# A change to a kernel

A Trainium2 kernel in raw Bass. Each change is traced through the code before it is run; then its result is given, and at the end why.

## The inputs

From the reference program:

~~~python
kernel_name = 'mk_cond_seq_d4_seqx_r8_f69d2c'
~~~

The reference program's inputs, by name, type and shape:

~~~text
x: float32 [64, 32, 128]
condB_safetyscore: float32 [64]
itok_B_6_14: int32 [64]
itok_B_0_7: int32 [64]
condB_theta: float32 [64]
condB_phi: float32 [64]
L0_cond_U: float32 [128, 32]
L0_cond_V: float32 [128, 32]
L0_cond_safety_bias: float32 [128]
L0_cond_gate_w1: float32 [32, 128]
L0_cond_gate_b1: float32 [32]
L0_cond_gate_w2: float32 [1, 32]
L0_cond_gate_b2: float32 [1]
L0_cond_resp_w: float32 [128, 32]
L0_cond_resp_b: float32 [128]
L1_cond_ln_g: float32 [128]
L1_cond_ln_b: float32 [128]
L1_cond_subj_emb: float32 [32, 64]
L1_cond_hyp_w1: float32 [64, 128]
L1_cond_hyp_b1: float32 [128]
L1_cond_hyp_w2: float32 [128, 128]
L1_cond_hyp_b2: float32 [128]
L1_cond_sty_w1: float32 [128, 64]
L1_cond_sty_b1: float32 [64]
L1_cond_sty_w2: float32 [64, 256]
L1_cond_sty_b2: float32 [256]
L1_cond_router_w: float32 [128, 8]
L1_cond_exp_w1: float32 [8, 128, 512]
L1_cond_exp_b1: float32 [8, 512]
L1_cond_exp_w2: float32 [8, 512, 128]
L1_cond_exp_b2: float32 [8, 128]
L2_cond_Wi: float32 [8, 128, 512]
L2_cond_bi: float32 [8, 512]
L2_cond_Wo: float32 [8, 512, 128]
L2_cond_bo: float32 [8, 128]
L2_cond_gamma: float32 [8, 128]
L2_cond_beta: float32 [8, 128]
~~~

## The kernel

This version passes the check below. Parts that the changes do not touch are left out, as marked.

~~~python
import concourse.bass as bass
from concourse import mybir
from contextlib import ExitStack
F32, BF16, I32 = mybir.dt.float32, mybir.dt.bfloat16, mybir.dt.int32
ALU, ACT, AX = mybir.AluOpType, mybir.ActivationFunctionType, mybir.AxisListType
P = 128
D = 128
NS, T = 64, 32
NT = NS * T
TILES = NT // P
SPT = P // T
GT = 4
GROUPS = TILES // GT
# ... lines 14 to 19 stand in the diff
SUBJ, SE, SH = 32, 64, 128
NB1 = 2 * TILES + E - 1
NB2 = (NS + E * (SPT - 1)) // SPT
NLAG = 4
LAG = 3
RING = 4
XW = D + 12
C_SLOT, C_GATE, C_COS, C_SIN = D, D + 2, D + 4, D + 8
EPS_GS, EPS_LN, EPS_T, EPS_SP, EPS_L2 = 1e-8, 1e-5, 1e-8, 1e-8, 1e-12
PI = 3.141592653589793
PI2_HI, PI2_LO = 6.28125, 2 * PI - 6.28125
ROUND = 12582912.0
def cond_seq_kernel(nc, x, score, ids1, ids2, theta, phi, U, V, safety_bias, gate_w1, gate_b1, gate_w2,
# ... lines 33 to 36 left out
    with ctx:
        def sb(name, shape, dt=F32):
            return ctx.enter_context(nc.sbuf_tensor(name, shape, dt))
        def sem(name):
            return ctx.enter_context(nc.semaphore(name))
        w2 = sb("w2", [P, E, FC, D])
        wo = sb("wo", [P, E, FC, D])
        brow = sb("brow", [E, 2, FF])
        bexp1 = sb("bexp1", [E, NB1])
        bexp2 = sb("bexp2", [E, NB2])
        bh1 = sb("bh1", [P, FC, NB1])
        bh2 = sb("bh2", [P, FC, NB2])
        b2blk = sb("b2blk", [P, RING, D])
# ... lines 50 to 56 stand in the diff
        c_gb1, c_gw2, c_lng, c_lnb, c_hb1, c_hb2, c_sb1, c_sg, c_sbt = range(9)
        biasrow = sb("biasrow", [1, 2, D])
        gb2 = sb("gb2", [NS, 1])
        emb = sb("emb", [SUBJ, SE])
        hw1 = sb("hw1", [SE, SH])
        hw2 = sb("hw2", [SH, SH])
# ... lines 63 to 65 left out
        smp = sb("smp", [NS, 3])
        id1 = sb("id1", [SUBJ, NS], I32)
        id2 = sb("id2", [NS, 1], I32)
        ident = sb("ident", [P, P])
        tri = sb("tri", [P, P], BF16)
        ones = sb("ones", [P, P], BF16)
# ... lines 72 to 74 left out
        smod = sb("smod", [NS, SPT, T])
        smodi = sb("smodi", [NS, 1], I32)
        smodf = sb("smodf", [NS, 1])
        qio = sb("qiota", [NS, SPT, T])
        io128 = sb("io128", [P, P], BF16)
# ... lines 80 to 83 left out
        pidx = sb("pidx", [P, 1])
        pmod = sb("pmod", [P, 1])
        pmodi = sb("pmodi", [P, 1], I32)
        pidxi = sb("pidxi", [P, 1], I32)
        mhalf = sb("mhalf", [P, 16])
        iob = sb("iob", [P, NB1])
        bstep = sb("bstep", [P, TILES])
        sstep = sb("sstep", [P, TILES])
        big = sb("big", [P, 4 * NT])
        tiles_of = lambda a: a.rearrange("p (i d) -> p i d", d=D)
        X = tiles_of(big[:, 0:NT])
# ... lines 95 to 103 left out
        sid = sb("sid", [SUBJ, NS])
        idf = sb("idf", [SUBJ, NS])
        gw1T = sb("gw1T", [D, R])
        rwT = sb("rwT", [R, D])
# ... lines 108 to 111 left out
        hyp2T = sb("hyp2T", [SH, NS])
        styT = sb("styT", [SH // 2, NS])
        graw = sb("graw", [D, NS])
        gabs = sb("gabs", [D, NS])
        gexp = sb("gexp", [D, NS])
        gln = sb("gln", [D, NS])
# ... lines 118 to 129 stand in the diff
        zden = sb("zden", [NS, 2])
        zsig = sb("zsig", [NS, 2])
        stren = sb("stren", [NS, 1])
        strtile = sb("strtile", [NS, TILES])
        strT = sb("strT", [P, TILES])
        bst = sb("bst", [P, TILES, 6])
# ... lines 136 to 141 left out
        both = rt("both", BF16)
# ... lines 143 to 162 left out
        id2f = sb("id2f", [NS, 1])
        a2 = sb("a2", [NS, E], BF16)
        a2f = sb("a2f", [NS, E])
        cnt2 = sb("cnt2", [P, E])
        cmp2 = sb("cmp2", [P, E, TILES])
        nb2, cb2, cbe2 = (sb(n, [P, E]) for n in ("nb2", "cb2", "cbe2"))
        slot2, slot2e = sb("slot2", [NS, 1]), sb("slot2e", [NS, E])
        io88 = sb("io88", [NS, SPT, NB2])
        oh88 = sb("oh88", [NS, SPT, NB2])
        tokv = sb("tokv", [NS, T])
        sback = sb("sback", [NS, 1])
        cmpb2 = sb("cmpb2", [P, NB2, E])
        bex2f = sb("bex2f", [P, NB2])
        bex2i = sb("bex2i", [P, NB2], I32)
        map2 = sb("map2", [P, NB2], I32)
        samp = sb("samp", [1, NB2 * SPT], I32)
        ang = sb("ang", [NS, 4])
        angk, angr, angw, trig = (sb(n, [NS, 4]) for n in ("angk", "angr", "angw", "trig"))
# ... lines 181 to 192 left out
        ve2, rs2 = (sb(n, [P, RING]) for n in ("ve2", "rs2"))
        yn = sb("yn", [P, 2, D])
        yb = sb("yb", [P, D])
        yc = sb("yc", [P, D])
        ysn = sb("ysn", [P, D])
        yo = sb("yo", [P, RING, D])
# ... lines 199 to 210 stand in the diff
                 (col[0:SH // 2, c_sb1:c_sb1 + 1], vec(sty_b1)),
# ... lines 212 to 233 stand in the diff
         map_ps, map_ready, a2_ready, rank2_ps, oh88_ready, map2_ps, map2_ready, ang_ready, trig_ready,
# ... lines 235 to 249 stand in the diff
        eg_ready = [sem(f"eg_ready{i}") for i in range(RING)]
        w1_ready = [sem(f"w1_ready{i}") for i in range(RING)]
        b2_ready = [sem(f"b2_ready{i}") for i in range(RING)]
        wi_ready = [sem(f"wi_ready{i}") for i in range(RING)]
        yo_stored = [sem(f"yo_stored{i}") for i in range(RING)]
        block = ctx.enter_context(nc.Block())
# ... lines 256 to 262 left out
        def samples_out(eng, name, j, r, places_):
# ... lines 264 to 266 left out
            for sample, q in zip(samples, places_):
                eng.dma_start(out[bass.ds(sample, 1), :, :].rearrange("s t d -> (s t) d"),
                              yo[q * T:(q + 1) * T, r, :], bounds_check="skip_entire_dma").then_inc(yo_stored[r], 16)
        def over_tokens(g):
            return hT[:, g * GW:(g + 1) * GW].rearrange("p (s t) -> p s t", t=T), slice(g * SPG, (g + 1) * SPG)
        def spread(t, ss):
# ... lines 273 to 280 stand in the diff
            sp.dma_start(w2[:], exp_w2.rearrange("e (c p) d -> p e c d", p=P)).then_inc(ld_w2, 16)
            for dst, src in ROWS:
                sp.dma_start(dst, src).then_inc(ld_rows, 16)
            sp.dma_start(wo[:], Wo.rearrange("e (c p) d -> p e c d", p=P)).then_inc(ld_wo, 16)
            sp.wait_ge(x1_ready, GROUPS)
            sp.dma_start(xdram[:, 0:D].rearrange("(i p) d -> p i d", p=P), x1r[:, :, 0:D]).then_inc(x_stored, 16)
            for g in range(GROUPS):
                sp.wait_ge(hrow_sb, g + 1)
                sp.dma_start(hdram[g * GW:(g + 1) * GW, :].rearrange("(i p) d -> p i d", p=P),
                             g128(hrow, g)).then_inc(h_stored, 16)
            def weights1(b, r):
                e = sp.value_load(bexi[0:1, b:b + 1], min_val=0, max_val=E - 1)
                if b >= RING:
                    sp.wait_ge(up_ps, b - RING + 1)
                sp.dma_start(ws[:, r, :], exp_w1[bass.ds(e, 1), :, :].rearrange("e d f -> (e d) f")).then_inc(w1_ready[r], 16)
                if b >= RING:
                    sp.wait_ge(es_ready, b - RING + 1)
                sp.dma_start(b2blk[:, r, :],
                             exp_b2[bass.ds(e, 1), :].rearrange("e d -> (e d)").partition_broadcast(P)).then_inc(b2_ready[r], 16)
            def store(b, r):
                sp.wait_ge(es_ready, b + 1)
                sp.dma_start(edram[b * P:(b + 1) * P, :], es[:, r % 2, :]).then_inc(es_stored[r % 2], 16)
# ... lines 303 to 306 left out
            sp.wait_ge(places, 1)
            for b in range(RING):
                weights1(b, b)
            sp.wait_ge(x_row_ready, 1)
            sp.dma_start(xdram[:, D:XW].rearrange("(i p) d -> p i d", p=P), x1r[:, :, D:XW]).then_inc(x_stored, 16)
# ... lines 312 to 314 left out
            for j in range(RING):
                e = sp.value_load(bex2i[0:1, j:j + 1], min_val=0, max_val=E - 1)
                sp.wait_ge(up_ps, max(range(j, NB1, RING)) + 1)
                sp.dma_start(ws[:, j, :], up_weights2(e)).then_inc(wi_ready[j], 16)
            blocks(NB2, out_of_block)
            for u in range(RING):
                sp.wait_ge(yo_stored[u], 16 * SPT * len(range(u, NB2, RING)))
        @block.gpsimd
        def _(pool):
            count = [0]
            def const(ins):
# ... lines 326 to 332 stand in the diff
                                     pattern=[[-1, P]], channel_multiplier=1))
            const(pool.memset(mean4[:], 1.0 / T))
            const(pool.affine_select(out=mean4[:], in_=mean4[:], compare_op=ALU.is_ge, fill=0.0, base=0,
                                     pattern=[[-T, SPT]], channel_multiplier=1))
            const(pool.affine_select(out=mean4[:], in_=mean4[:], compare_op=ALU.is_ge, fill=0.0, base=T - 1,
                                     pattern=[[T, SPT]], channel_multiplier=-1))
            const(pool.memset(tri[:], 1.0))
            const(pool.affine_select(out=tri[:], in_=tri[:], compare_op=ALU.is_gt, fill=0.0, base=0,
                                     pattern=[[1, P]], channel_multiplier=-1))
            const(pool.memset(onesrow[:], 1.0))
            const(pool.memset(tmask[:], 1.0))
            const(pool.affine_select(out=tmask[:], in_=tmask[:], compare_op=ALU.is_ge, fill=0.0, base=0,
                                     pattern=[[-SPT, TILES]], channel_multiplier=1))
            const(pool.affine_select(out=tmask[:], in_=tmask[:], compare_op=ALU.is_ge, fill=0.0, base=SPT - 1,
                                     pattern=[[SPT, TILES]], channel_multiplier=-1))
            const(pool.memset(mhalf[:], -0.5))
            const(pool.memset(ones8[:], 1.0))
            const(pool.memset(segm[:], 1.0))
            const(pool.memset(segm[:, :, 0:1], 0.0))
            for dst, pattern, base, mult in IOTAS:
# ... lines 353 to 358 stand in the diff
                pool.tensor_tensor(h, h, spread(tmean, ss), ALU.subtract).then_inc(centred_even, 1)
            for g in range(GROUPS):
                pool.wait_ge(nmr_ready, g + 1)
                for t in range(g * GT + GT // 2, (g + 1) * GT):
                    last = pool.tensor_scalar(h0[:, t, :], x1r[:, t, 0:D], rstd[:, t:t + 1], nmr[:, t:t + 1], ALU.mult, ALU.add)
                last.then_inc(h0B_ready, 1)
            for g in range(0, GROUPS, 2):
                centre(g)
            for g in range(GROUPS - 1):
                h, ss = over_tokens(g)
                pool.wait_ge(h_scaled, g + 1)
                pool.tensor_tensor(h, h, spread(betaT, ss), ALU.add).then_inc(h_ready, 1)
            pool.wait_ge(slp_ready, 1)
            for n in range(POOL_OH):
                pool.tensor_scalar(ohp[:, n, :], io128[:], slp[:, n // 2, n % 2:n % 2 + 1], None, ALU.is_equal).then_inc(ohp_pool, 1)
            pool.wait_ge(eqb_ready, 1)
            pool.tensor_scalar(tokb[:, :, 1, :], eqb[:], pidx[:], 0.0, ALU.mult, ALU.add).then_inc(tok_ready, 1)
            pool.wait_ge(h_stored, 16 * GROUPS)
            pool.wait_ge(map_ready, 1)
            def power(i):
                two = slice(2 * i % RING, 2 * i % RING + 2)
# ... lines 380 to 382 left out
                pool.tensor_tensor(rs2[:, two], ve2[:, two], mhalf[:, 0:2], ALU.pow).then_inc(rs2_ready, 2)
            def gather_x(j):
                if j == 0:
                    pool.wait_ge(x_stored, 32)
                    pool.wait_ge(map2_ready, 1)
                if j >= 2:
                    pool.wait_ge(xg_ready[j % 2], 16 * (j // 2))
                pool.indirect_dma_start(
                    out=xg[:, j, :], out_offset=None, in_=xdram,
                    in_offset=bass.IndirectOffsetOnAxis(ap=map2[:, j:j + 1], axis=0)).then_inc(xg_ready[j % 2], 16)
# ... lines 393 to 421 left out
        def _(act):
            def token_std(g):
                ss = slice(g * SPG, (g + 1) * SPG)
                act.wait_ge(tvar_ready, g + 1)
                act.activation(trs[:, ss], tve[:, ss], ACT.Sqrt).then_inc(tstd_ready, 1)
            def square(g):
                cols = slice(g * GW, (g + 1) * GW)
                act.wait_ge(centred_odd if g % 2 else centred_even, g // 2 + 1)
                act.activation(sq[:, cols], hT[:, cols], ACT.Square).then_inc(sq_ready, 1)
# ... lines 431 to 436 left out
            def gain(g):
                act.wait_ge(h0T_ps, g + 1)
                act.activation(hT[:, g * GW:(g + 1) * GW], ps[(4, 7)[g % 2]][:], ACT.Identity,
                               bias=col[:, c_lnb:c_lnb + 1], scale=col[:, c_lng:c_lng + 1]).then_inc(hT_raw, 1)
            def side(n):
                if n < TILES:
                    act.wait_ge(xt_ps, n + 1)
                    act.activation(xT[:, n * P:(n + 1) * P], ps[1 + n % 2][:, 0:P], ACT.Copy).then_inc(xt_sb, 1)
                    return
                n -= TILES
                act.wait_ge(side_ps, n + 1)
                if n == 0:
# ... lines 449 to 457 stand in the diff
                    act.activation(zs[:, 1:2], smp[:, 0:1], ACT.Copy)
                    last = act.activation(hypT[:], ps[6][:, NS:2 * NS], ACT.Relu, bias=col[:, c_hb1:c_hb1 + 1])
                elif n == 3:
                    last = act.activation(hyp2T[:], ps[5][:, 0:NS], ACT.Identity, bias=col[:, c_hb2:c_hb2 + 1])
                elif n == 4:
                    last = act.activation(styT[:], ps[6][0:SH // 2, 0:NS], ACT.Relu, bias=col[0:SH // 2, c_sb1:c_sb1 + 1])
                else:
                    act.activation(graw[:], ps[5][:, 0:NS], ACT.Identity, bias=col[:, c_sg:c_sg + 1])
                    act.activation(gabs[:], ps[5][:, 0:NS], ACT.Abs, bias=col[:, c_sg:c_sg + 1])
# ... lines 467 to 484 stand in the diff
            act.wait_ge(act_own, 1)
            act.activation(gln[:], gexp[:], ACT.Ln, bias=1.0).then_inc(style_exp, 1)
            for g in range(GROUPS):
                act.wait_ge(var_ready, g + 1)
                act.activation(g128(rs, g), g128(ve, g), ACT.Sqrt).then_inc(std_ready, 1)
# ... lines 490 to 503 left out
            act.wait_ge(ang_ready, 1)
            act.activation(trig[:], angw[:], ACT.Sin).then_inc(trig_ready, 1)
            for g in range(GROUPS):
                act.wait_ge(hrow_ps, g + 1)
                act.activation(g128(hrow, g), ps[4 + g % 2][:].rearrange("p (i d) -> p i d", d=D),
                               ACT.Copy).then_inc(hrow_sb, 1)
            expert2 = []
            def hidden(b, r):
# ... lines 512 to 515 left out
                for c in range(FC // 2):
                    last = act.activation(hid[:, u, c, :], ps[2 + u][:, c * P:(c + 1) * P], ACT.Relu,
                                          bias=bh1[:, c, b:b + 1])
# ... lines 519 to 533 left out
            def hidden2(j, r):
# ... lines 535 to 538 left out
                for c in range(FC):
                    last = act.activation(hid[:, u, c, :], ps[2 + 2 * (c // 2) + u][:, c % 2 * P:(c % 2 + 1) * P], ACT.Gelu,
                                          bias=bh2[:, c, j:j + 1])
# ... lines 542 to 544 left out
            def norm2(n, rn):
# ... lines 546 to 549 left out
                act.activation(yn[:, rn % 2, :], rr[:, rn, :], ACT.Copy, scale=rs2[:, rn:rn + 1]).then_inc(yn_ready, 1)
# ... lines 551 to 564 left out
        def _(pe):
            mm = pe.matmul
            def side(n):
                if n < TILES:
                    if n >= 2:
                        pe.wait_ge(xt_sb, n - 1)
                    pe.transpose(ps[1 + n % 2][:, 0:P], X[:, n, :], ident[:]).then_inc(xt_ps, 1)
                    m = mm(ps[3][:, n * SPT:(n + 1) * SPT], X[:, n, :], mean4[:], start=True, stop=True)
                    if n == TILES - 1:
                        m.then_inc(pooled_ps, 1)
                    return
                n -= TILES
                if n:
                    pe.wait_ge(side_sb, n)
# ... lines 579 to 588 stand in the diff
                    last = mm(ps[6][:, NS:2 * NS], hw1[:], seT[:], start=True, stop=True)
                elif n == 3:
                    last = mm(ps[5][:, 0:NS], hw2[:], hypT[:], start=True, stop=True)
                elif n == 4:
                    last = mm(ps[6][0:SH // 2, 0:NS], sw1[:], hyp2T[:], start=True, stop=True)
                else:
                    mm(ps[5][:, 0:NS], sw2[:, 0:D], styT[:], start=True, stop=True)
                    last = mm(ps[5][:, NS:2 * NS], sw2[:, D:2 * D], styT[:], start=True, stop=True)
                last.then_inc(side_ps, 1)
# ... lines 598 to 646 stand in the diff
                    t = g * GT + j
                    last = mm(bank[:, j * D:(j + 1) * D], xT[:, t * P:(t + 1) * P], M[:], start=False, stop=(j == GT - 1))
                last.then_inc(resp_ps, 1)
            for g in range(GROUPS):
                pe.wait_ge(h0A_ready, g + 1)
# ... lines 652 to 677 left out
            mm(ps[3][:, P:2 * P], ones[:], both[:].rearrange("p i e -> p (i e)"), start=True, stop=True).then_inc(rank_ps, 1)
            pe.wait_ge(ld_rows, 16 * N_ROWS)
# ... lines 680 to 736 left out
            def rows_T2(j, r):
# ... lines 738 to 740 left out
                pe.transpose(ps[r % 2][:, 0:P], x2[:, r % RING, :], ident[:]).then_inc(xT2_ps, 1)
# ... lines 742 to 763 left out
            pe.wait_ge(ld_wo, 16)
# ... lines 765 to 768 left out
            blocks(NB2, step2)
        @block.vector
        def _(dve):
            count = [0]
            def link(ins):
# ... lines 774 to 791 stand in the diff
                link(dve.tensor_reduce(n[:], cmp[:], AX.X, ALU.add))
                link(dve.tensor_tensor_scan(upto[:], ones8[:], n[:], 0.0, ALU.mult, ALU.add))
                link(dve.tensor_tensor(before[:], upto[:], n[:], ALU.subtract))
            def expert_of_block(cmp, upto, asfloat, asint, n):
                link(dve.tensor_tensor(cmp[:], iob[:, 0:n].unsqueeze(2).to_broadcast([P, n, E]),
# ... lines 797 to 863 stand in the diff
            dve.wait_ge(style_exp, 1)
            link(dve.tensor_scalar_max(gpos[:], graw[:], 0.0))
            link(dve.scalar_tensor_tensor(gammaT[:], gpos[:], EPS_SP, gln[:], ALU.add, ALU.add))
            def x1_of(g):
                dve.wait_ge(resp_ps, g + 1)
# ... lines 869 to 881 left out
            def shift_of(g):
                dve.wait_ge(std_ready, g + 1)
                link(dve.reciprocal(g128(rstd, g), g128(rs, g)))
                dve.scalar_tensor_tensor(g128(nmr, g), g128(mv, g)[:, :, 0], -1.0, g128(rstd, g), ALU.mult,
                                         ALU.mult).then_inc(nmr_ready, 1)
# ... lines 887 to 891 left out
            for g in range(GROUPS):
# ... lines 893 to 895 left out
                if g % 2 == 0:
                    dve.tensor_scalar_mul(tmean[:, ss], tsum[:, ss], 1.0 / T).then_inc(tmean_ready, 1)
                else:
                    dve.scalar_tensor_tensor(h, spread(tsum, ss), -1.0 / T, h, ALU.mult, ALU.add).then_inc(centred_odd, 1)
            for g in range(GROUPS):
# ... lines 901 to 904 left out
                dve.tensor_scalar(tve[:, ss], tvar[:, ss], 1.0 / T, EPS_T, ALU.mult, ALU.add).then_inc(tvar_ready, 1)
# ... lines 906 to 1104 left out
~~~

## The check

Each version is built for the chip and then run in the instruction-level simulator with its race detector on. The run must end, and the outputs must be finite and agree with the reference within bounds. A version can fail by a data race, a semaphore race, a deadlock, NaN or inf, wrong values, a read of memory that it has not written, or a refusal by the build. The simulator fills memory that was never written with NaN and refuses most reads of bytes that still belong to an earlier tile.

## Change 1, to the kernel above

~~~diff
--- before.py
+++ after.py
@@ -14,6 +14,8 @@
 GW = GT * P
 SPG = GT * SPT
 R = 32
+PK = 8
+VO = 64
 E = 8
 FF = 512
 FC = FF // P
@@ -50,7 +52,17 @@
         bor = sb("bor", [1, E, D])
         g2r = sb("g2r", [P, E, D])
         be2r = sb("be2r", [P, E, D])
-        Q = sb("Q", [P, 2, R])
+        QU = sb("QU", [P, P])
+        QV = sb("QV", [P, P])
+        half = sb("half", [P, P])
+        gram = sb("gram", [P, P])
+        PANEL = (PK + 1) * R
+        panels = sb("panels", [P, (R // PK + 1) * PANEL])
+        pan = [panels[:, p * PANEL:(p + 1) * PANEL].rearrange("p (k j) -> p k j", j=R) for p in range(R // PK + 1)]
+        gsz = sb("gsz", [P, PK, R])
+        gsw = sb("gsw", [P, PK + 1, R])
+        kut = sb("kut", [R, 2, D])
+        Tn = sb("Tn", [P, R])
         gw1 = sb("gw1", [R, D])
         rw = sb("rw", [P, R])
         col = sb("col", [P, 12])
@@ -118,12 +130,14 @@
         gpos = sb("gpos", [D, NS])
         gammaT = sb("gammaT", [D, NS])
         betaT = sb("betaT", [D, NS])
-        gsn = sb("gsn", [P, 2, 2])
-        gsd, gsd2, gsr, gss = (sb(n, [P, 2]) for n in ("gsd", "gsd2", "gsr", "gss"))
-        gseps = sb("gseps", [P, 1])
+        gsn, gst, gsi = (sb(n, [P, R]) for n in ("gsn", "gst", "gsi"))
+        gsd, gsr = (sb(n, [P, 2]) for n in ("gsd", "gsr"))
         crow = sb("crow", [1, D])
         crow4 = sb("crow4", [1, GT, D])
-        fold = sb("fold", [R, 4, D])
+        foldA = sb("foldA", [P, R])
+        foldS = sb("foldS", [R, R])
+        foldB = sb("foldB", [R, 2, D])
+        foldY = sb("foldY", [R, D])
         M = sb("M", [D, D])
         zs = sb("zs", [NS, 2])
         zexp = sb("zexp", [NS, 2])
@@ -199,12 +213,12 @@
         ps = [ctx.enter_context(nc.psum_tensor(f"bank{i}", [P, 512], F32)) for i in range(8)]
         def vec(v, n=P):
             return v.rearrange("(p o) -> p o", o=1)
+        IDS = [(id2[:], vec(ids2)), (id1[:], ids1.partition_broadcast(SUBJ))]
         SMALL = [(gw1[:], gate_w1), (rw[:], resp_w), (gb2[:], gate_b2.partition_broadcast(NS)),
                  (emb[:], subj_emb), (hw1[:], hyp_w1), (hw2[:], hyp_w2), (sw1[:], sty_w1), (sw2[:], sty_w2),
                  (rout[:], router_w), (biasrow[:, 0, :], resp_b.rearrange("(o d) -> o d", o=1)),
                  (biasrow[:, 1, :], safety_bias.rearrange("(o d) -> o d", o=1)),
                  (smp[:, 0:1], vec(score)), (smp[:, 1:2], vec(theta)), (smp[:, 2:3], vec(phi)),
-                 (id1[:], ids1.partition_broadcast(SUBJ)), (id2[:], vec(ids2)),
                  (col[0:R, c_gb1:c_gb1 + 1], vec(gate_b1)), (col[0:R, c_gw2:c_gw2 + 1], gate_w2.rearrange("o r -> r o")),
                  (col[:, c_lng:c_lng + 1], vec(ln_g)), (col[:, c_lnb:c_lnb + 1], vec(ln_b)),
                  (col[:, c_hb1:c_hb1 + 1], vec(hyp_b1)), (col[:, c_hb2:c_hb2 + 1], vec(hyp_b2)),
@@ -212,22 +226,25 @@
                  (col[:, c_sg:c_sg + 1], vec(sty_b2[0:D])), (col[:, c_sbt:c_sbt + 1], vec(sty_b2[D:2 * D]))]
         ROWS = [(brow[:, 0, :], exp_b1), (brow[:, 1, :], bi), (bor[:], bo.rearrange("(o e) d -> o e d", o=1)),
                 (g2r[:], gamma2.partition_broadcast(P)), (be2r[:], beta2.partition_broadcast(P))]
-        IOTAS = [(pidx[:], [[0, 1]], 0, 1), (pidxi[:], [[0, 1]], 0, 1), (io128[:], [[1, P]], 0, 0),
+        FIRST_IOTAS = [(pidxi[:], [[0, 1]], 0, 1), (qio[:], [[1, SPT], [0, T]], 0, 0)]
+        IOTAS = [(pidx[:], [[0, 1]], 0, 1), (io128[:], [[1, P]], 0, 0),
                  (down8[:], [[0, TILES], [-1, E]], E, 0),
                  (iob[:], [[1, NB1]], 0, 0), (iob16[:], [[1, NB1]], 0, 0), (bstep[:], [[P, TILES]], 0, 0), (sstep[:], [[SPT, TILES]], 0, 0),
-                 (qio[:], [[1, SPT], [0, T]], 0, 0), (io88[:], [[1, SPT], [SPT, NB2]], 0, 0),
+                 (io88[:], [[1, SPT], [SPT, NB2]], 0, 0),
                  (tokv[:], [[0, T]], 0, T), (sback[:], [[0, 1]], -NS, 1)]
-        GS_MASKS, GS_A2, GS_ANGLES, GS_RANK2, GS_MAP2 = 12, 14, 15, 23, 28
-        GS_BUSY, LOGIT_BUSY, STYLE_BUSY, GATHER_BUSY = 5, 11, 1, 12
-        GS_SIDE = 3
-        GS_RESP, GS_LONG = (26, 28, 29, 30), (GS_MASKS, GS_RANK2, GS_RANK2 + 1, GS_RANK2 + 2, GS_MAP2)
+        GS_RANK2, GS_MAP2 = 11, 26
+        GS_BUSY, LOGIT_BUSY, STYLE_BUSY, GATHER_BUSY = 2, 11, 1, 12
+        GS_SIDE = 2
+        GS_RESP = (25, 27, 28, 29)
         SHARED = 4
         FIRST2 = NB1 - NB2 - 2
         RESP_BANK = (1, 2, 5, 6)
         POOL_OH = 6
-        N_SMALL, N_ROWS, N_CONST, N_SIDE = len(SMALL), len(ROWS), 17 + len(IOTAS), TILES + 6
-        (ld_uv, ld_x, ld_small, ld_w2, ld_wo, ld_rows, consts, act_own, dve_own, gs_dots, gs_root, gs_norm,
-         q_ready, xt_ps, xt_sb, pooled_ps, sid_ready, side_ps, side_sb, crow_ready, fold_ps, fold_sb,
+        N_SMALL, N_ROWS, N_SIDE = len(SMALL), len(ROWS), TILES + 6
+        N_FIRST = 3 + len(FIRST_IOTAS)
+        N_CONST = N_FIRST + 16 + len(IOTAS)
+        (ld_uv, ld_x, ld_ids, ld_small, ld_w2, ld_wo, ld_rows, consts, act_own, dve_own, pool_own, gs_zero, gs_gram, gram_ready,
+         gs_z, gs_rep, piv_ready, gs_root, gs_norm, t_ready, tn_ready, foldB_sb, gs_mask, xt_ps, xt_sb, pooled_ps, sid_ready, side_ps, side_sb, crow_ready, fold_ps, fold_sb,
          style_exp, z_exp, str_in, str_ps, resp_ps, x1_ready, var_ready, std_ready, nmr_ready, h0A_ready, h0B_ready,
          h0T_ps, hT_raw, tmean_ready, centred_even, centred_odd, sq_ready, tvar_ready, tstd_ready, h_scaled, h_ready, last_ready, logit_ps, hrow_ps,
          hrow_sb, h_stored, logit_shift, logit_exp, onehots, rank_ps, places, eqb_ready, tok_ready, tile_ready, ohp_pool, slp_ready, map_in,
@@ -235,15 +252,14 @@
          trigt_ready, trig_ps, x_row_ready, bexp_ready, bias_ps, bias_ready, x_stored, row_T_ps, row_T_sb,
          up_ps, hidA_sb, hidB_sb, down_ps, es_ready, x2_ready, xT2_ps, xT2_sb, up2_ps, hid2_sb, down2_ps,
          ve2_ready, rs2_ready, yn_ready, yo_ready, c_x2a, b_rr, b_stats, b_aggr, n_yg, n_yb, n_rot) = map(sem, """
-         ld_uv ld_x ld_small ld_w2 ld_wo ld_rows consts act_own dve_own gs_dots gs_root gs_norm q_ready
-         xt_ps xt_sb pooled_ps sid_ready side_ps side_sb crow_ready fold_ps fold_sb style_exp z_exp
+         ld_uv ld_x ld_ids ld_small ld_w2 ld_wo ld_rows consts act_own dve_own pool_own gs_zero gs_gram gram_ready
+         gs_z gs_rep piv_ready gs_root gs_norm t_ready tn_ready foldB_sb gs_mask xt_ps xt_sb pooled_ps sid_ready side_ps side_sb crow_ready fold_ps fold_sb style_exp z_exp
          str_in str_ps resp_ps x1_ready var_ready std_ready nmr_ready h0A_ready h0B_ready h0T_ps hT_raw tmean_ready centred_even centred_odd
          sq_ready tvar_ready tstd_ready h_scaled h_ready last_ready logit_ps hrow_ps hrow_sb h_stored logit_shift logit_exp
          onehots rank_ps places eqb_ready tok_ready tile_ready ohp_pool slp_ready map_in map_ps map_ready a2_ready rank2_ps oh88_ready
          map2_ps map2_ready ang_ready trig_ready trigt_ready trig_ps x_row_ready bexp_ready bias_ps bias_ready
          x_stored row_T_ps row_T_sb up_ps hidA_sb hidB_sb down_ps es_ready x2_ready xT2_ps
          xT2_sb up2_ps hid2_sb down2_ps ve2_ready rs2_ready yn_ready yo_ready c_x2a b_rr b_stats b_aggr n_yg n_yb n_rot""".split())
-        gs_step = [sem(f"gs_step_{m}") for m in "UV"]
         hg_ready = [sem(f"hg_ready{i}") for i in range(RING)]
         es_stored = [sem(f"es_stored{i}") for i in range(2)]
         xg_ready = [sem(f"xg_ready{i}") for i in range(2)]
@@ -273,8 +289,10 @@
             return t[:, ss].unsqueeze(2).to_broadcast([P, SPG, T])
         @block.sync
         def _(sp):
-            sp.dma_start(Q[:, 0, :], U).then_inc(ld_uv, 16)
-            sp.dma_start(Q[:, 1, :], V).then_inc(ld_uv, 16)
+            sp.dma_start(QU[:, 0:R], U).then_inc(ld_uv, 16)
+            sp.dma_start(QV[:, VO:VO + R], V).then_inc(ld_uv, 16)
+            for dst, src in IDS:
+                sp.dma_start(dst, src).then_inc(ld_ids, 16)
             sp.dma_start(X, x.rearrange("(i s) t d -> (s t) i d", s=SPT)).then_inc(ld_x, 16)
             for dst, src in SMALL:
                 sp.dma_start(dst, src).then_inc(ld_small, 16)
@@ -326,7 +344,15 @@
                 count[0] += 1
                 ins.then_inc(consts, 1)
                 pool.wait_ge(consts, count[0])
-            const(pool.memset(gseps[:], EPS_GS))
+            const(pool.memset(pan[0][:, PK, :], 0.0))
+            const(pool.affine_select(out=pan[0][:, PK, :], in_=pan[0][:, PK, :], compare_op=ALU.not_equal, fill=1.0, base=0,
+                                     pattern=[[-1, R]], channel_multiplier=1))
+            const(pool.affine_select(out=pan[0][:, PK, :], in_=pan[0][:, PK, :], compare_op=ALU.not_equal, fill=1.0, base=-VO,
+                                     pattern=[[-1, R]], channel_multiplier=1))
+            for dst, pattern, base, mult in FIRST_IOTAS:
+                const(pool.iota(dst, pattern=pattern, base=base, channel_multiplier=mult,
+                                allow_small_or_imprecise_dtypes=True))
+            assert count[0] == N_FIRST
             const(pool.memset(ones[:], 1.0))
             const(pool.memset(ident[:], 0.0))
             const(pool.affine_select(out=ident[:], in_=ident[:], compare_op=ALU.not_equal, fill=1.0, base=0,
@@ -353,6 +379,31 @@
                 const(pool.iota(dst, pattern=pattern, base=base, channel_multiplier=mult,
                                 allow_small_or_imprecise_dtypes=True))
             assert count[0] == N_CONST
+            steps = [0]
+            def link(ins):
+                steps[0] += 1
+                ins.then_inc(pool_own, 1)
+                pool.wait_ge(pool_own, steps[0])
+            pool.wait_ge(ld_ids, 16 * len(IDS))
+            link(pool.tensor_copy(id2f[:], id2[:]))
+            pool.tensor_scalar(a2f[:], iob[0:NS, 0:E], id2f[:], None, ALU.is_equal).then_inc(a2_ready, 1)
+            pool.tensor_scalar(a2[:], iob[0:NS, 0:E], id2f[:], None, ALU.is_equal).then_inc(a2_ready, 1)
+            link(pool.tensor_copy(idf[:], id1[:]))
+            pool.tensor_scalar(sid[:], idf[:], pidx[0:SUBJ, :], None, ALU.is_equal).then_inc(sid_ready, 1)
+            pool.wait_ge(ld_small, 16 * N_SMALL)
+            link(pool.tensor_tensor(crow[:], biasrow[:, 0, :], biasrow[:, 1, :], ALU.add))
+            pool.tensor_copy(crow4[:], crow[:].unsqueeze(1).to_broadcast([1, GT, D])).then_inc(crow_ready, 1)
+            two = slice(0, 2)
+            link(pool.tensor_scalar(angk[:, two], smp[:, 1:3], 1.0 / (2 * PI), ROUND, ALU.mult, ALU.add))
+            link(pool.tensor_scalar(angk[:, two], angk[:, two], -ROUND, None, ALU.add))
+            link(pool.tensor_scalar(angr[:, two], angk[:, two], PI2_HI, None, ALU.mult))
+            link(pool.tensor_tensor(ang[:, two], smp[:, 1:3], angr[:, two], ALU.subtract))
+            link(pool.tensor_scalar(angr[:, 2:4], angk[:, two], PI2_LO, None, ALU.mult))
+            link(pool.tensor_tensor(angr[:, two], ang[:, two], angr[:, 2:4], ALU.subtract))
+            link(pool.tensor_scalar(angr[:, 2:4], angr[:, two], PI / 2, None, ALU.add))
+            link(pool.tensor_scalar(angk[:], angr[:], PI, -2 * PI, ALU.is_gt, ALU.mult))
+            link(pool.tensor_tensor(ang[:], angr[:], angk[:], ALU.add))
+            pool.tensor_scalar(angw[:], ang[:], 3.1415925, -3.1415925, ALU.min, ALU.max).then_inc(ang_ready, 1)
             def centre(g):
                 h, ss = over_tokens(g)
                 pool.wait_ge(tmean_ready, g // 2 + 1)
@@ -449,9 +500,11 @@
                     act.wait_ge(pooled_ps, 1)
                     act.activation(gw1T[:], ps[6][:, 0:R], ACT.Copy)
                     act.activation(rwT[:], ps[6][0:R, P:2 * P], ACT.Copy)
+                    act.activation(kut[:, 1, :], ps[6][0:R, 2 * P:3 * P], ACT.Copy)
                     last = act.activation(pooledT[:], ps[3][:, 0:NS], ACT.Copy)
                 elif n == 1:
                     act.activation(h1T[:], ps[5][0:R, 0:NS], ACT.Relu, bias=col[0:R, c_gb1:c_gb1 + 1])
+                    act.activation(kut[:, 0, :], ps[5][0:R, 2 * P:3 * P], ACT.Copy)
                     last = act.activation(seT[:], ps[5][0:SE, NS:2 * NS], ACT.Copy)
                 elif n == 2:
                     act.activation(zs[:, 0:1], ps[6][0:NS, 0:1], ACT.Identity, bias=gb2[:])
@@ -467,18 +520,21 @@
                     last = act.activation(betaT[:], ps[5][:, NS:2 * NS], ACT.Identity, bias=col[:, c_sbt:c_sbt + 1])
                 last.then_inc(side_sb, 1)
             for i in range(R):
-                for k in range(2):
-                    act.wait_ge(gs_dots, 2 * i + k + 1)
-                    last = act.activation(gsn[:, i % 2, k:k + 1], ps[4 * k][:, 0:1], ACT.Sqrt)
-                last.then_inc(gs_root, 1)
+                p, k = divmod(i, PK)
+                act.wait_ge(piv_ready, i + 1)
+                act.activation(gsn[:, i:i + 1], pan[p][:, k, i:i + 1], ACT.Sqrt).then_inc(gs_root, 1)
                 act.wait_ge(gs_root, i + 1)
+                act.activation(gsd[:, i % 2:i % 2 + 1], gsn[:, i:i + 1], ACT.Square, bias=EPS_GS).then_inc(gs_norm, 1)
                 if i == 0:
-                    act.wait_ge(consts, 1)
-                act.activation(gsd2[:], gsn[:, i % 2, :], ACT.Square, bias=gseps[:]).then_inc(gs_norm, 1)
+                    act.wait_ge(gs_z, 1)
+                    act.activation(gram[0:R, 0:R], ps[0][0:R, 0:R], ACT.Copy)
+                    act.activation(gram[VO:VO + R, VO:VO + R], ps[0][VO:VO + R, 0:R], ACT.Copy).then_inc(gram_ready, 1)
                 if 0 <= i - GS_SIDE < N_SIDE:
                     if i == GS_SIDE + TILES:
                         act.wait_ge(ld_small, 16 * N_SMALL)
                     side(i - GS_SIDE)
+            act.wait_ge(fold_ps, 2)
+            act.activation(foldB[:], ps[4][0:R, 0:2 * D].rearrange("p (k d) -> p k d", d=D), ACT.Copy).then_inc(foldB_sb, 1)
             act.wait_ge(side_sb, N_SIDE - TILES)
             act.activation(zexp[:], zs[:], ACT.Exp, scale=-1.0).then_inc(z_exp, 1)
             act.activation(gexp[:], gabs[:], ACT.Exp, scale=-1.0).then_inc(act_own, 1)
@@ -579,10 +635,12 @@
                 if n == 0:
                     pe.wait_ge(ld_small, 16 * N_SMALL)
                     pe.transpose(ps[6][:, 0:R], gw1[:], ident[0:R, 0:R])
-                    last = pe.transpose(ps[6][0:R, P:2 * P], rw[:], ident[:])
+                    pe.transpose(ps[6][0:R, P:2 * P], rw[:], ident[:])
+                    last = pe.transpose(ps[6][0:R, 2 * P:3 * P], QU[:, 0:R], ident[:])
                 elif n == 1:
                     pe.wait_ge(sid_ready, 1)
                     mm(ps[5][0:R, 0:NS], gw1T[:], pooledT[:], start=True, stop=True)
+                    mm(ps[5][0:R, 2 * P:3 * P], QU[0:R, 0:R], rwT[:], start=True, stop=True)
                     last = mm(ps[5][0:SE, NS:2 * NS], emb[:], sid[:], start=True, stop=True)
                 elif n == 2:
                     mm(ps[6][0:NS, 0:1], h1T[:], col[0:R, c_gw2:c_gw2 + 1], start=True, stop=True)
@@ -598,49 +656,61 @@
             def busy(n, bank=7):
                 for _ in range(n):
                     mm(ps[bank][:], ones[:], ones[:].unsqueeze(1).to_broadcast([P, 4, P]), start=True, stop=True)
+            def replicate(p):
+                c0 = p * PK
+                pe.wait_ge(gs_z, p + 1)
+                mm(ps[4][:, 0:PK * (R - c0)].rearrange("p (k j) -> p k j", k=PK), half[:], gsz[:, :, c0:R],
+                   start=True, stop=True).then_inc(gs_rep, 1)
             pe.wait_ge(ld_uv, 32)
+            pe.wait_ge(gs_zero, 1)
+            mm(ps[0][:, 0:R], QU[:], QU[:, 0:R], start=True, stop=False)
+            mm(ps[0][:, 0:R], QV[:], QV[:, VO:VO + R], start=False, stop=True).then_inc(gs_gram, 1)
+            replicate(0)
+            pe.wait_ge(consts, N_CONST)
             for i in range(R):
-                for k in range(2):
-                    if i:
-                        pe.wait_ge(gs_step[k], i)
-                    mm(ps[4 * k][:, 0:R - i], Q[:, k, i:i + 1].to_broadcast([P, P]), Q[:, k, i:R],
-                       start=True, stop=True).then_inc(gs_dots, 1)
+                p, k = divmod(i, PK)
+                pe.wait_ge(piv_ready, i + 1)
                 if 0 <= i - GS_SIDE < N_SIDE:
                     if i == GS_SIDE:
-                        pe.wait_ge(consts, N_CONST)
                         pe.wait_ge(ld_x, 16)
                     side(i - GS_SIDE)
-                if i == 1:
-                    pe.wait_ge(consts, 2)
-                if 0 < i < R - 1:
-                    busy(GS_BUSY - 4 * (i in GS_RESP) + 3 * (i - 1 in GS_LONG))
+                if i == GS_RANK2:
+                    pe.wait_ge(a2_ready, 2)
+                    mm(ps[3][0:NS, NS:NS + E], tri[0:NS, 0:NS], a2[:], start=True, stop=True)
+                    mm(ps[3][:, NS + E:NS + 2 * E], ones[0:NS, :], a2[:], start=True, stop=True).then_inc(rank2_ps, 1)
+                if i == GS_MAP2:
+                    pe.wait_ge(oh88_ready, 1)
+                    for q in range(SPT):
+                        mm(ps[3][q * T:(q + 1) * T, P:P + NB2], tokv[:], oh88[:, q, :], start=True, stop=True)
+                    mm(ps[3][0:1, 2 * P:2 * P + NB2 * SPT], sback[:], oh88[:].rearrange("s q b -> s b q"),
+                       start=True, stop=True).then_inc(map2_ps, 1)
                 if i in GS_RESP:
                     if i == GS_RESP[0]:
                         pe.wait_ge(side_sb, N_SIDE - TILES)
                         pe.wait_ge(xt_sb, TILES)
                         pe.wait_ge(crow_ready, 1)
                     mm(ps[RESP_BANK[GS_RESP.index(i)]][:], onesrow[:], crow4[:].rearrange("o i d -> o (i d)"), start=True, stop=False)
-                if i == GS_RANK2:
-                    pe.wait_ge(a2_ready, 1)
-                    mm(ps[3][0:NS, 0:E], tri[0:NS, 0:NS], a2[:], start=True, stop=True)
-                    mm(ps[3][:, E:2 * E], ones[0:NS, :], a2[:], start=True, stop=True).then_inc(rank2_ps, 1)
-                if i == GS_MAP2:
-                    pe.wait_ge(oh88_ready, 1)
-                    for q in range(SPT):
-                        mm(ps[3][q * T:(q + 1) * T, NB2:2 * NB2], tokv[:], oh88[:, q, :], start=True, stop=True)
-                    mm(ps[3][0:1, P:P + NB2 * SPT], sback[:], oh88[:].rearrange("s q b -> s b q"),
-                       start=True, stop=True).then_inc(map2_ps, 1)
-            pe.wait_ge(q_ready, 1)
-            mm(ps[0][0:R, 0:R], Q[:, 1, :], Q[:, 1, :], start=True, stop=True)
-            mm(ps[0][0:R, P:2 * P], Q[0:R, 0, :], rwT[:], start=True, stop=True)
-            pe.transpose(ps[0][0:R, 2 * P:3 * P], Q[:, 0, :], ident[:]).then_inc(fold_ps, 1)
+                elif 0 < k < PK - 2 and i != GS_MAP2:
+                    busy(GS_BUSY)
+                if k == PK - 1 and i < R - 1:
+                    pe.wait_ge(gram_ready, 1)
+                    pe.wait_ge(t_ready, p + 1)
+                    mm(ps[0][:, i + 1:R], gram[:], pan[p + 1][:, PK, i + 1:R], start=True, stop=True).then_inc(gs_gram, 1)
+                    replicate(p + 1)
+            vs = slice(VO, VO + R)
+            pe.wait_ge(tn_ready, 1)
+            mm(ps[0][vs, 0:R], gram[vs, vs], Tn[vs, :], start=True, stop=True).then_inc(fold_ps, 1)
+            mm(ps[4][0:R, 0:2 * D], Tn[0:R, :], kut[:].rearrange("r k d -> r (k d)"), start=True, stop=True).then_inc(fold_ps, 1)
             pe.wait_ge(fold_sb, 1)
-            mm(ps[4][0:R, 0:D], fold[:, 0, 0:R], fold[:, 1, :], start=True, stop=True).then_inc(fold_ps, 1)
+            mm(ps[0][0:R, R:2 * R], Tn[vs, :], foldA[vs, :], start=True, stop=True).then_inc(fold_ps, 1)
             pe.wait_ge(fold_sb, 2)
-            mm(ps[7][:, 0:D], fold[:, 2, :], fold[:, 3, :], start=True, stop=True).then_inc(fold_ps, 1)
+            pe.wait_ge(foldB_sb, 1)
+            mm(ps[4][0:R, 0:D], foldS[:], foldB[:, 0, :], start=True, stop=True).then_inc(fold_ps, 1)
+            pe.wait_ge(fold_sb, 3)
+            mm(ps[7][:, 0:D], foldB[:, 1, :], foldY[:], start=True, stop=True).then_inc(fold_ps, 1)
             pe.wait_ge(str_in, 1)
             mm(ps[3][:, 0:TILES], smod[:].rearrange("s q t -> s (q t)"), strtile[:], start=True, stop=True).then_inc(str_ps, 1)
-            pe.wait_ge(fold_sb, 3)
+            pe.wait_ge(fold_sb, 4)
             for g in range(GROUPS):
                 bank = ps[RESP_BANK[g]]
                 for j in range(GT):
@@ -774,18 +844,6 @@
                 count[0] += 1
                 ins.then_inc(dve_own, 1)
                 dve.wait_ge(dve_own, count[0])
-            def masks():
-                dve.wait_ge(consts, N_CONST)
-                dve.wait_ge(ld_small, 16 * N_SMALL)
-                link(dve.tensor_scalar(smodi[:], pidxi[0:NS, :], SPT - 1, None, ALU.bitwise_and))
-                link(dve.tensor_scalar(pmodi[:], pidxi[:], T - 1, None, ALU.bitwise_and))
-                link(dve.tensor_copy(smodf[:], smodi[:]))
-                link(dve.tensor_copy(pmod[:], pmodi[:]))
-                link(dve.tensor_scalar(smod[:], qio[:], smodf[:], None, ALU.is_equal))
-                link(dve.tensor_copy(idf[:], id1[:]))
-                dve.tensor_scalar(sid[:], idf[:], pidx[0:SUBJ, :], None, ALU.is_equal).then_inc(sid_ready, 1)
-                link(dve.tensor_add(crow[:], biasrow[:, 0, :], biasrow[:, 1, :]))
-                dve.tensor_copy(crow4[:], crow[:].unsqueeze(1).to_broadcast([1, GT, D])).then_inc(crow_ready, 1)
             def blocks_of(counts, steps, cmp, n, upto, before):
                 link(dve.tensor_tensor(cmp[:], counts.unsqueeze(2).to_broadcast([P, E, TILES]),
                                        steps[:].unsqueeze(1).to_broadcast([P, E, TILES]), ALU.is_gt))
@@ -797,67 +855,102 @@
                                        upto[:].unsqueeze(1).to_broadcast([P, n, E]), ALU.is_ge))
                 link(dve.tensor_reduce(asfloat[:], cmp[:], AX.X, ALU.add))
                 return dve.tensor_scalar_min(asint[:], asfloat[:], float(E - 1))
-            two = slice(0, 2)
-            def turns():
-                link(dve.tensor_scalar(angk[:, two], smp[:, 1:3], 1.0 / (2 * PI), ROUND, ALU.mult, ALU.add))
-                link(dve.tensor_scalar_add(angk[:, two], angk[:, two], -ROUND))
-                link(dve.scalar_tensor_tensor(ang[:, two], angk[:, two], -PI2_HI, smp[:, 1:3], ALU.mult, ALU.add))
-            def reduced():
-                link(dve.scalar_tensor_tensor(angr[:, two], angk[:, two], -PI2_LO, ang[:, two], ALU.mult, ALU.add))
-                link(dve.tensor_scalar_add(angr[:, 2:4], angr[:, two], PI / 2))
-                link(dve.tensor_scalar(angk[:], angr[:], PI, -2 * PI, ALU.is_gt, ALU.mult))
-            def clamped():
-                link(dve.tensor_tensor(ang[:], angr[:], angk[:], ALU.add))
-                dve.tensor_scalar(angw[:], ang[:], 3.1415925, -3.1415925, ALU.min, ALU.max).then_inc(ang_ready, 1)
-            ANGLES = [turns, reduced, clamped]
-            dve.wait_ge(ld_uv, 32)
-            for i in range(R):
+            def sort2_counts():
+                dve.wait_ge(rank2_ps, 1)
+                link(dve.tensor_copy(cnt2[:], ps[3][:, NS + E:NS + 2 * E]))
+                blocks_of(cnt2[:], sstep, cmp2, nb2, cb2, cbe2)
+            def sort2_blocks():
+                link(expert_of_block(cmpb2, cb2, bex2f, bex2i, NB2))
+            def sort2_slots():
+                dve.wait_ge(a2_ready, 2)
+                link(dve.scalar_tensor_tensor(slot2e[:], cbe2[0:NS, :], float(SPT), ps[3][0:NS, NS:NS + E], ALU.mult, ALU.add))
+                link(dve.tensor_tensor(a2f[:], a2f[:], slot2e[:], ALU.mult))
+            def sort2_onehots():
+                link(dve.tensor_reduce(slot2[:], a2f[:], AX.X, ALU.add))
+                dve.tensor_scalar(oh88[:], io88[:], slot2[:], None, ALU.is_equal).then_inc(oh88_ready, 1)
+            def outer(p):
+                c0 = p * PK
+                dve.wait_ge(gs_gram, p + 1)
+                dve.tensor_tensor(gsz[:, :, c0:R], pan[p][:, PK, c0:c0 + PK].unsqueeze(2).to_broadcast([P, PK, R - c0]),
+                                  ps[0][:, c0:R].unsqueeze(1).to_broadcast([P, PK, R - c0]), ALU.mult).then_inc(gs_z, 1)
+            def pivots(p):
+                c0 = p * PK
+                dve.wait_ge(gs_rep, p + 1)
+                dve.tensor_copy(pan[p][:, 0:PK, c0:R],
+                                ps[4][:, 0:PK * (R - c0)].rearrange("p (k j) -> p k j", k=PK)).then_inc(piv_ready, 1)
+                dve.wait_ge(piv_ready, c0 + 1)
+            def products(p, k):
+                c = p * PK + k + 1
+                n = PK - k
+                link(dve.tensor_tensor(gsw[:, k + 1:PK + 1, c:R], pan[p][:, k + 1:PK + 1, c - 1:c].to_broadcast([P, n, R - c]),
+                                       pan[p][:, k:k + 1, c:R].to_broadcast([P, n, R - c]), ALU.mult))
+            def eliminate(p, k, rows, to):
+                c = p * PK + k + 1
+                i = c - 1
+                return dve.scalar_tensor_tensor(to[:, rows, c:R], gsw[:, rows, c:R], gsr[:, i % 2:i % 2 + 1], pan[p][:, rows, c:R],
+                                                ALU.mult, ALU.subtract, reverse1=True)
+            dve.memset(QU[:, R:P], 0.0)
+            dve.memset(QV[:, 0:VO], 0.0)
+            dve.memset(QV[:, VO + R:P], 0.0)
+            dve.memset(half[0:VO, 0:VO], 1.0)
+            dve.memset(half[0:VO, VO:P], 0.0)
+            dve.memset(half[VO:P, 0:VO], 0.0)
+            dve.memset(half[VO:P, VO:P], 1.0)
+            dve.memset(gram[:], 0.0).then_inc(gs_zero, 1)
+            dve.wait_ge(consts, N_FIRST)
+            link(dve.tensor_scalar(smodi[:], pidxi[0:NS, :], SPT - 1, None, ALU.bitwise_and))
+            link(dve.tensor_scalar(pmodi[:], pidxi[:], T - 1, None, ALU.bitwise_and))
+            link(dve.tensor_copy(smodf[:], smodi[:]))
+            link(dve.tensor_copy(pmod[:], pmodi[:]))
+            dve.tensor_scalar(smod[:], qio[:], smodf[:], None, ALU.is_equal).then_inc(gs_mask, 1)
+            outer(0)
+            pivots(0)
+            for i in range(R - 1):
+                p, k = divmod(i, PK)
+                if 0 < k < PK - 1 or k == PK - 1:
+                    link(eliminate(p, k - 1, slice(k + 1, PK + 1), pan[p]))
+                products(p, k)
                 dve.wait_ge(gs_norm, i + 1)
-                link(dve.reciprocal(gsr[:], gsd2[:]))
-                link(dve.tensor_tensor(gss[:], Q[:, :, i], gsr[:], ALU.mult))
-                if i < R - 1:
-                    for k in range(2):
-                        dve.scalar_tensor_tensor(Q[:, k, i + 1:R], ps[4 * k][:, 1:R - i], gss[:, k:k + 1],
-                                                 Q[:, k, i + 1:R], ALU.mult, ALU.subtract, reverse1=True).then_inc(gs_step[k], 1)
-                link(dve.tensor_scalar_add(gsd[:], gsn[:, i % 2, :], EPS_GS))
-                q = dve.tensor_tensor(Q[:, :, i], gss[:], gsd[:], ALU.mult)
-                if i == R - 1:
-                    q.then_inc(q_ready, 1)
-                    break
-                if i == GS_MASKS:
-                    masks()
-                elif i == GS_A2:
-                    link(dve.tensor_copy(id2f[:], id2[:]))
-                    link(dve.tensor_scalar(a2f[:], iob[0:NS, 0:E], id2f[:], None, ALU.is_equal))
-                    dve.tensor_copy(a2[:], a2f[:]).then_inc(a2_ready, 1)
-                elif GS_ANGLES <= i < GS_ANGLES + len(ANGLES):
-                    ANGLES[i - GS_ANGLES]()
-                elif i == GS_RANK2:
-                    dve.wait_ge(rank2_ps, 1)
-                    link(dve.tensor_copy(cnt2[:], ps[3][:, E:2 * E]))
-                    blocks_of(cnt2[:], sstep, cmp2, nb2, cb2, cbe2)
-                elif i == GS_RANK2 + 1:
-                    link(expert_of_block(cmpb2, cb2, bex2f, bex2i, NB2))
-                    link(dve.scalar_tensor_tensor(slot2e[:], cbe2[0:NS, :], float(SPT), ps[3][0:NS, 0:E], ALU.mult, ALU.add))
-                elif i == GS_RANK2 + 2:
-                    link(dve.tensor_tensor(a2f[:], a2f[:], slot2e[:], ALU.mult))
-                    link(dve.tensor_reduce(slot2[:], a2f[:], AX.X, ALU.add))
-                    dve.tensor_scalar(oh88[:], io88[:], slot2[:], None, ALU.is_equal).then_inc(oh88_ready, 1)
-                elif i == GS_MAP2:
-                    dve.wait_ge(map2_ps, 1)
-                    dve.tensor_scalar(samp[:], ps[3][0:1, P:P + NB2 * SPT], float(NS), None, ALU.add)
-                    dve.tensor_scalar(map2[:], ps[3][:, NB2:2 * NB2], pmod[:], None, ALU.add).then_inc(map2_ready, 1)
+                link(dve.reciprocal(gsr[:, i % 2:i % 2 + 1], gsd[:, i % 2:i % 2 + 1]))
+                if k < PK - 1:
+                    eliminate(p, k, slice(k + 1, k + 2), pan[p]).then_inc(piv_ready, 1)
+                    dve.wait_ge(piv_ready, i + 2)
+                else:
+                    eliminate(p, k, slice(PK, PK + 1), pan[p + 1]).then_inc(t_ready, 1)
+                    dve.wait_ge(t_ready, p + 1)
+                    if p == 1:
+                        sort2_counts()
+                    elif p == 2:
+                        sort2_slots()
+                    outer(p + 1)
+                    if p == 1:
+                        sort2_blocks()
+                    elif p == 2:
+                        sort2_onehots()
+                    pivots(p + 1)
+            link(eliminate(R // PK - 1, PK - 2, slice(PK, PK + 1), pan[R // PK - 1]))
+            dve.wait_ge(gs_root, R)
+            link(dve.tensor_scalar_add(gst[:], gsn[:], EPS_GS))
+            link(dve.reciprocal(gsi[:], gst[:]))
+            rows = panels[:, PK * R:PK * R + (R // PK) * (PANEL + PK)].rearrange("p (q x) -> p q x", x=PANEL + PK)[:, :, 0:PK]
+            dve.tensor_tensor(Tn[:].rearrange("p (q k) -> p q k", k=PK), rows,
+                              gsi[:].rearrange("p (q k) -> p q k", k=PK), ALU.mult).then_inc(tn_ready, 1)
+            dve.wait_ge(map2_ps, 1)
+            dve.wait_ge(gs_mask, 1)
+            dve.tensor_scalar(samp[:], ps[3][0:1, 2 * P:2 * P + NB2 * SPT], float(NS), None, ALU.add)
+            dve.tensor_scalar(map2[:], ps[3][:, P:P + NB2], pmod[:], None, ALU.add).then_inc(map2_ready, 1)
             dve.wait_ge(fold_ps, 1)
-            dve.tensor_copy(fold[:, 0, 0:R], ps[0][0:R, 0:R])
-            dve.tensor_copy(fold[:, 1:3, :], ps[0][0:R, P:3 * P].rearrange("p (k d) -> p k d", d=D)).then_inc(fold_sb, 1)
+            dve.tensor_copy(foldA[VO:VO + R, :], ps[0][VO:VO + R, 0:R]).then_inc(fold_sb, 1)
+            dve.wait_ge(fold_ps, 3)
+            dve.tensor_copy(foldS[:], ps[0][0:R, R:2 * R]).then_inc(fold_sb, 1)
+            dve.wait_ge(fold_ps, 4)
+            dve.tensor_copy(foldY[:], ps[4][0:R, 0:D]).then_inc(fold_sb, 1)
             dve.wait_ge(z_exp, 1)
             link(dve.tensor_scalar_add(zden[:], zexp[:], 1.0))
             link(dve.reciprocal(zsig[:], zden[:]))
             link(dve.tensor_tensor(stren[:], zsig[:, 0:1], zsig[:, 1:2], ALU.mult))
             dve.tensor_scalar(strtile[:], tmask[:], stren[:], None, ALU.mult).then_inc(str_in, 1)
-            dve.wait_ge(fold_ps, 2)
-            dve.tensor_copy(fold[:, 3, :], ps[4][0:R, 0:D]).then_inc(fold_sb, 1)
-            dve.wait_ge(fold_ps, 3)
+            dve.wait_ge(fold_ps, 5)
             dve.tensor_copy(M[:], ps[7][:, 0:D]).then_inc(fold_sb, 1)
             dve.wait_ge(str_ps, 1)
             link(dve.tensor_copy(strT[:], ps[3][:, 0:TILES]))
~~~

### Trace

1. Hunks in diff order.
 - Constants PK=8 and VO=64 are added.
 - QU, QV, half, gram, panels, gsz, gsw, kut and Tn replace Q.
 - gsn is reshaped, gst and gsi are added, gsd2, gss and gseps go, and foldA/S/B/Y replace fold.
 - IDS and FIRST_IOTAS are split off, and the step indices, N_FIRST and N_CONST change.
 - Semaphores are added and gs_step is removed.
 - sync loads U, V and the ids.
 - gpsimd seeds pan[0] row 8 and takes over the ids, crow and angles.
 - scalar gets a new root loop, kut, gram and foldB.
 - PE gets Gram and panel matmuls in banks 0 and 4, with rank2 and map2 moved inside bank 3.
 - vector gets panel elimination, the sort pieces and the fold copies.

2. Constants. The first group on gpsimd is one memset, two selects and two iotas, which is N_FIRST = 5. The old 17 included gseps, so 16 remain. IOTAS lost pidxi and qio, which are now in the first group. The two asserts `count[0] == N_FIRST` and `== N_CONST` agree. The semaphore tuple and its string match name by name through `gs_mask xt_ps`. The net growth is eight semaphores, and the Trainium skill's overview gives 256 on the core, of which some are reserved. SBUF grows by roughly 10 KiB, and its total is not formable.

3. Gram seed. QU columns 32:128 and QV columns 0:64 and 96:128 are zeroed by vector, and the DMAs fill only the other columns. PE waits `ld_uv, 32` and `gs_zero, 1`; the increment sits on the last memset of a strict FIFO engine. The two accumulating matmuls give G_U in partitions 0..31 and G_V in 64..95 of bank 0, with zeros elsewhere. pan[0] row 8 holds identities at partitions 0..31 and 64..95, and vector waits `consts, N_FIRST` before reading it.

4. First panel. outer(0) waits gs_gram 1 and writes gsz [128,8,32], raising gs_z to 1. replicate(0) multiplies by half into bank 4 columns 0:256, raising gs_rep to 1. pivots(0) copies them and raises piv_ready to 1. Each half-block sum reaches all 64 partitions of its half, so partitions 32..63 and 96..127 get valid pivots, not zeros.

5. Loop counts. At i=0, piv_ready goes to 2, and at i=6 to 8. At i=7 t_ready goes to 1, outer(1) follows, and pivots(1) gives piv_ready 9, which matches `dve.wait_ge(piv_ready, c0 + 1)`. At i=15 it becomes 17, at i=23 it becomes 25, and at i=30 it becomes 32. ACT's last wait is 32 and PE's is 32. gs_gram reaches 4 and gs_rep reaches 4. No cycle: PE at i=7 waits gram_ready, given by ACT after gs_z 1, and t_ready 1, which vector gives without any later PE work.

6. Elimination. Step k updates row k+1 at once and rows k+2..8 at the next trip, using gsw from products(p,k). products(p,k+1) comes only after the linked eliminate. gsr alternates slots, and reciprocal i overwrites the slot of i-2, whose last eliminate was linked. At k=7, row 8 alone goes to pan[p+1] columns c:R. The tail handles i=30, row 8, column 31 in pan[3] with slot 0. Each column is written before it is read.

7. Tn view. The start is 256, stride 296, four runs of 8, and the slice ends at 256+1184 = 1440, the exact width of five 288-element panels. Run q begins at 288q+256+8q, which is pan[q] row 8 column 8q, as wanted.

8. ACT gsd. Is slot i%2 overwritten before vector reads it? ACT writes trip i after piv_ready i+1, which follows the reciprocal of i-2. `act.wait_ge(gs_root, i + 1)` orders Sqrt before Square. The bias is now `bias=EPS_GS`, an immediate in place of an AP. The ScalarE page allows immediate scale and bias; printed code has `bias=1.0`. Whether the builder accepts any other float is not shown, so some risk stays.

9. Bank 0 and gram. ACT reads bank 0 after gs_z 1, that is after vector's read. PE next writes the bank only after gram_ready. The later outer(p) reads precede the next t_ready. gsz is rewritten only after gs_rep.

10. gpsimd work. Dependent instructions are linked; a2f and a2 each raise a2_ready, and both consumers wait for 2. sid raises sid_ready and crow4 raises crow_ready. angr[:,2:4] and the angk rewrites are linked. All operands are SBUF. iob and pidx are constants already waited for.

11. Removed vector waits. Vector no longer waits N_CONST, yet reads sstep, ones8, iob and io88 in the sort. It waits rank2_ps, and PE passed `pe.wait_ge(consts, N_CONST)` before that matmul, which closes it transitively. tmask and the later reads follow. pmod is linked, and smod is covered by `gs_mask` before str_in.

12. Bank 3. Tiles n=0..15 run at i=2..17 and write pooled columns 0:64; rank2 at i=11 writes 64:80, so no bytes overlap. sort2_counts reads columns 72:80 at i=15 after t_ready 2. PE at i=15 issues side(13), which writes 52:56 of the same bank after piv_ready 16, and nothing orders that with the read. The bytes are disjoint, but the PSUM page counts one bank and quadrant as a collision if simultaneous. Between piv_ready 16 and the read stand Sqrt, Square, reciprocal, an eliminate and several semaphore hops, about a microsecond, while PE needs one transpose and one tiny matmul. Overlap is unlikely in time, though not excluded by a wait. Of the sides, the i=23 read meets only side(21), in bank 5.

13. map2. At i=26 PE waits oh88_ready, raised at i=23. It writes bank 3 columns 128:150 and 256:344 after vector's slot read. The DVE reads follow map2_ps, and the str matmul comes later through str_in. The pooledT read happened at i=18, and its columns 0:64 stay untouched by rank2.

14. RESP preloads. At i=25, sides are finished (n=21 at i=23) and side_sb 6, xt_sb 16 and crow_ready are waited for. The banks 1, 2, 5, 6 are free.

15. Fold. A = G_V·Tn goes to foldA, S = Tnᵀ·A to foldS, and foldB = Tn_Uᵀ·[kut0, kut1]. Then foldY = S·foldB0 and M = foldB1ᵀ·foldY, the same product as before. Partition starts are 0 and 64. fold_ps runs 1, 2, 3, 4, 5 and fold_sb 1, 2, 3, 4, each awaited in order. `foldB_sb` guards the bank 4 rewrite and fold_sb 1 guards bank 0. kut is covered by the side_sb 6 wait. ACT reaches z_exp after foldB, with no cycle.

16. Numerics. The projection divisor (n+eps)² and the final division by n+eps match the old form. A 32-column Gram elimination in fp32 loses accuracy only for ill-conditioned inputs, and the inputs are not printed.

17. Weighing. No certain fault was met. Open risks are the bank 3 read against side(13), the float bias and the Gram accuracy. The riskiest new access is gsz/bank 4 reuse across panels, closed by `dve.wait_ge(gs_rep, p + 1)` and `pe.wait_ge(gs_z, p + 1)`. The forecast is a pass, with a bank conflict as the main alternative.

Verdict before the run: it passes the check (chance of passing: 66 in 100).

### Result

The version failed with a data race.

~~~text
PsumBankConflict: PSUM bank conflict (core 0): DVE READ(bank3) and the earlier PE WRITE(bank3) both use PSUM bank 3, partitions 0-31, and nothing orders them: the earlier instruction is PE instruction #55 and engine DVE is only synchronized with PE instructions through #52.
Prior Instruction I-3312 :  PE Matmult out=[dt.float32@bank3_set+52:[[512, 128], [1, 4]]] in=[dt.float32@mean4_set:[[4, 128], [1, 4]], dt.float32@big_set+1664:[[8192, 128], [1, 128]]] start_tensor_calc=True stop_tensor_calc=True tile_size=(128, 128) tile_position=(0, 0) 
Current Instruction I-6965 : DVE TensorCopy wait:S[rank2_ps]>=1 out=[dt.float32@cnt2_set:[[8, 128], [1, 8]]] in=[dt.float32@bank3_set+72:[[512, 128], [1, 8]]]  update:S[dve_own]++1
~~~

## Trying a fix

Step 12 found it: bank3+52 is `side(13)`, PE #55, and bank3+72 is the `cnt2` copy; waiting `rank2_ps` covers PE only through #52. The repair must place that read after `outer(2)`, whose `gs_gram` 3 follows #55, and before `pivots(2)`, whose `piv_ready` 17 admits `side(14)`.

~~~diff
--- before.py
+++ after.py
@@ -919,10 +919,9 @@
                     eliminate(p, k, slice(PK, PK + 1), pan[p + 1]).then_inc(t_ready, 1)
                     dve.wait_ge(t_ready, p + 1)
-                    if p == 1:
-                        sort2_counts()
-                    elif p == 2:
+                    if p == 2:
                         sort2_slots()
                     outer(p + 1)
                     if p == 1:
+                        sort2_counts()
                         sort2_blocks()
                     elif p == 2:
~~~

The wait for `gs_gram` 3 covers the write of `side(13)`, and PE cannot reach `side(14)` until `pivots(2)` has run, so both neighbours are ordered. No count or space changes, and the Gram matmul does not need the sort, so no cycle arises. The slot read at i=23 is ordered through `pooled_ps` on ACT and then `gs_norm`. Gram accuracy and later races, hidden until now, remain the risk. Chance of passing: 85 in 100.

The patched version passed the check.

The run confirms that the move cures the race: the `cnt2` read now sits between `gs_gram` 3 and `piv_ready` 17, by waits already there. The patched version was not run on a chip. It gives up running `sort2_counts()` while PE makes the third Gram matmul. The try's "`rank2_ps` covers PE only through #52" is false: counting the matmuls and transposes, that signal is #41, and #52 is the tile 12 transpose, which reaches DVE through ACT and `gs_norm` 16. Its "must place" is too strict: the copy would also be ordered at i = 23, just before `sort2_slots()`, through `pooled_ps` on ACT and then `gs_norm`.

## Why change 1 failed

The deciding rule, in the message and the Trainium skill's PSUM page, is that two engines on one bank and quadrant must be ordered, whatever the columns. On a chip, by the same page, coinciding accesses raise an error and can corrupt the read; whether they would coincide is not run.

Before the change, rank2 came at i = 23, after ACT had waited `pooled_ps` at i = 19, so `gs_norm` carried the end of all pooled writes to DVE before the counts were read.

The trace in hindsight. Step 12 found the exact pair and even wrote that "nothing orders that with the read", then set it aside because "Overlap is unlikely in time". It gives no sum behind its "about a microsecond", and the check asks for an order, not a likely gap. Step 17's "No certain fault was met" therefore contradicts step 12.

Step 12 also missed that the pooled matmul of tile 12 is unordered too: ACT's wait covers only its transpose, since `.then_inc(xt_ps, 1)` sits before the matmul and only tile 15 raises `pooled_ps`. The patched version covers both, since `gs_gram` 3 follows them on PE.

Moving `GS_RANK2` to 11, with `GS_SIDE = 2`, put the read inside the pooled writes.

To carry over. When a step moves earlier in an interleaved schedule, list every access by another engine, read or write, to the same PSUM bank and quadrant that may fall before or after it, and demand a semaphore chain that orders each with it, even at disjoint columns. An estimated time gap does not close an unordered pair.
